# A change to a kernel

A Trainium2 kernel in raw Bass. Each change is traced through the code before it is run; then its result is given, and at the end why.

## The inputs

From the reference program:

~~~python
kernel_name = 'mk_early_fusion_d1_tok_img512_r4_25bf9b'
~~~

The reference program's inputs, by name, type and shape:

~~~text
x: float32 [64, 3, 224, 224]
txt: float32 [64, 32, 128]
L0_tok_conv_w: float32 [768, 128]
L0_tok_conv_b: float32 [128]
L0_tok_cls_token: float32 [1, 1, 128]
L0_tok_pos_embed: float32 [1, 197, 128]
L0_tok_ln1_w: float32 [4, 128]
L0_tok_ln1_b: float32 [4, 128]
L0_tok_qkv_w: float32 [4, 128, 384]
L0_tok_qkv_b: float32 [4, 384]
L0_tok_proj_w: float32 [4, 128, 128]
L0_tok_proj_b: float32 [4, 128]
L0_tok_ln2_w: float32 [4, 128]
L0_tok_ln2_b: float32 [4, 128]
L0_tok_fc1_w: float32 [4, 128, 256]
L0_tok_fc1_b: float32 [4, 256]
L0_tok_fc2_w: float32 [4, 256, 128]
L0_tok_fc2_b: float32 [4, 128]
L0_tok_norm_w: float32 [128]
L0_tok_norm_b: float32 [128]
L0_attn_ln_g: float32 [128]
L0_attn_ln_b: float32 [128]
L0_attn_W_proj: float32 [128, 256]
L0_attn_conv_w: float32 [128, 1, 4]
L0_attn_conv_b: float32 [128]
L0_attn_W_x: float32 [128, 64]
L0_attn_W_dt: float32 [32, 128]
L0_attn_b_dt: float32 [128]
L0_attn_A_log: float32 [128, 16]
L0_attn_D: float32 [128]
L0_ffn_W1: float32 [128, 128]
L0_ffn_b1: float32 [128]
L0_ffn_W2: float32 [128, 128]
L0_ffn_b2: float32 [128]
~~~

## The kernel

This version passes the check below. Parts that the changes do not touch are left out, as marked.

~~~python
from contextlib import ExitStack
import concourse.bass as bass
from concourse import mybir
F32 = mybir.dt.float32
BF16 = mybir.dt.bfloat16
ACT = mybir.ActivationFunctionType
ALU = mybir.AluOpType
AX = mybir.AxisListType
P = 128
ARENA = 33500
CREDIT = 3
def shift(u, d):
    q, par, lq = u
    n = par + d
    return (q + n // 2, n % 2, lq + n // 2)
def V(u, k=1, j=0):
    q, par = u[:2]
    return q * (2 * k) + ((par + CREDIT) * k + j + 1)
def VD(u, n):
    return u[0] * (16 * n) + 16 * n
def early_fusion(nc, x, txt, conv_w, conv_b, cls_token, pos_embed, ln1_w, ln1_b, qkv_w, qkv_b,
                 proj_w, proj_b, ln2_w, ln2_b, fc1_w, fc1_b, fc2_w, fc2_b, norm_w, norm_b,
                 m_ln_g, m_ln_b, m_W_proj, m_conv_w, m_conv_b, m_W_x, m_W_dt, m_b_dt, m_A_log, m_D,
                 f_W1, f_b1, f_W2, f_b2, out, scratch, debug=None):
    B, CH, IMG, _ = x.shape
    D = conv_w.shape[1]
    DEPTH = ln1_w.shape[0]
    NT = pos_embed.shape[1]
    PS = 16
    G = IMG // PS
    NP = G * G
    HEADS, HD = 8, D // 8
# ... lines 33 to 35 left out
    PAIRS = UNITS // 2
    TXT = txt.shape[1]
    S = NT + TXT
# ... lines 39 to 43 left out
    KT = (P, NT - P)
    SCALE = HD ** -0.5
    with ExitStack() as ctx:
# ... lines 47 to 49 left out
        def sem(name):
            if name not in sems:
                sems[name] = ctx.enter_context(nc.semaphore(name))
            return sems[name]
        def passed(eng):
            eng.sem_inc(sem("s_passed"), 1)
# ... lines 56 to 94 left out
        s_const = sem("s_const")
        s_init = sem("s_init")
        s_wl = sem("s_wl")
        s_xl = [sem("s_xl0"), sem("s_xl1")]
        s_posT = sem("s_posT")
        s_pose = sem("s_pose")
        s_emb = sem("s_emb")
        s_hemb = sem("s_hemb")
        NXL = 2 * 2 * CH
        with nc.Block() as block:
# ... lines 105 to 120 left out
            def _(sp):
                for half in range(2):
                    for c in range(CH):
                        r = (half * CH + c) * PS
                        src = conv_w.rearrange("(c i f j) n -> f c i j n", c=CH, i=PS, f=2)[half, c]
                        sp.dma_start(wconv[r:r + PS], src).then_inc(s_wl, 16)
# ... lines 127 to 130 left out
                def load(u):
                    q, par = u
                    for half in range(2):
                        for c in range(CH):
                            for b in range(2):
                                r = (half * CH + c) * PS
                                src = x[bass.ds(q * 4 + (par * 2 + b), 1), c].rearrange(
                                    "b (g i) w -> i (b g) w", i=PS)[:, :, 8 * half:]
                                dst = patches[r:r + PS, par, b].rearrange(
                                    "p (g w) -> p g w", w=IMG)[:, :, 0:IMG - 8 * half]
                                sp.dma_start(dst, src).then_inc(s_xl[par], 16)
                load((0, 0))
                load((0, 1))
                with sp.Fori(1, PAIRS) as q:
                    for par in range(2):
                        sp.wait_ge(s_emb, q * 2 + (par - 1))
                        passed(sp)
                        load((q, par))
            @block.tensor
            def _(pe):
# ... lines 151 to 154 left out
                with pe.Fori(0, PAIRS) as q:
                    for par in range(2):
                        pe.wait_ge(s_xl[par], VD((q, par), NXL))
# ... lines 158 to 164 left out
            def _(dve):
# ... lines 166 to 170 left out
                with dve.Fori(0, PAIRS) as q:
                    for par in range(2):
                        dve.wait_ge(s_emb, q * 2 + (par + 1))
                        dst = h[:, bass.ds(q * (2 * T2) + par * T2, T2)].rearrange("p (b n) -> p b n", n=NT)
                        dve.tensor_tensor(dst[:, :, 1:NT],
# ... lines 176 to 178 left out
        if debug == "embed":
            s_dbg = sem("s_dbg")
# ... lines 181 to 187 left out
        stack = carve(2, 2, HEADS * T2, dt=BF16)
        vaug = carve(2, 2 * 2 * HEADS * 2 * HD)
# ... lines 190 to 195 left out
        mparts = carve(2, 2, 32, dt=BF16)
        mrows = carve(2, NT + 1, dt=BF16)
        sq, rs, y = carve(T2), carve(T2), carve(T2)
        qk32 = carve(2, T2)
        res32 = carve(2, T2)
        parts = carve(3, 2, T2, dt=BF16)
        act = carve(2, T2)
        wqkv_raw = carve(3 * D)
        wqk_perm = carve(2, D)
        bqkv_row = carve(3 * D)
        bqk_perm = carve(2, D)
        wq_f, wk_f, wv_f = carve(D), carve(D), carve(D)
        wproj_pad = carve(2, D)
        wproj_raw = carve(D)
        wfc1_raw = carve(2 * D)
        wfc1_f = carve(2 * D)
        wfc2 = carve(2, D)
        vecs = carve(8)
        bias = carve(8)
        msel = carve(HG, P, dt=BF16)
        L1W, L1B, L2W, L2B, PB, F2B, F1B = 0, 1, 2, 3, 4, 5, 6
        QB, KB, VB, HB, OB = 0, 1, 2, 3, 5
        Q_TERMS = (0, 0, 0, 1, 1, 2)
        K_TERMS = (0, 1, 2, 0, 1, 0)
        NLD = 2 * len(Q_TERMS)
        KROWS = HD * len(Q_TERMS)
        NWL = 4 + 1 + 1 + 1 + 1 + 1 + 1 + 6 + 2
        vau = [vaug[:, p_, :].rearrange("p (b t h c) -> p b t h c", b=2, t=2, h=HEADS) for p_ in range(2)]
        for n_ in ("p_centered p_squared p_vared p_logged p_rstd p_normed p_qk_mm p_v_mm p_qk_out p_v_out "
                   "p_hi p_res p_mid p_lo t_projected t_added t_centered t_squared t_vared t_logged t_rstd "
                   "t_normed t_fc1 t_gelu t_fc2 t_done").split():
            sem(n_)
        for n_ in "a_scores a_max a_hi a_res a_mid a_lo a_mT a_mrows a_keys a_exp a_pv a_sums a_logsum a_rsum a_out".split():
            sem(n_)
        STEPS = 4
        PER = {"a_scores": 8, "a_max": 8, "a_keys": 8, "a_exp": 8}
        W = {n_: PER.get(n_, STEPS) if n_[:2] == "a_" else 1 for n_ in sems if n_[:2] in ("p_", "t_", "a_")}
        def credit(eng, names):
            for n_ in names.split():
# ... lines 235 to 241 stand in the diff
        s_bmm = sem("s_bmm")
        s_bias = sem("s_bias")
        s_zero = sem("s_zero")
        s_ones = sem("s_ones")
        s_sel = sem("s_sel")
        FOLDS, BMMS, BIASES = 8, 2, 4
# ... lines 248 to 284 stand in the diff
                    rnd((base + it, 1, it), prep=True, tail=True)
# ... lines 286 to 291 stand in the diff
        with nc.Block() as block:
            @block.sync
            def _(sp):
                def fold(L):
                    sp.wait_ge(s_zero, 5)
                    done(sp, "t_done", (L * PAIRS - 1, 1, 0))
                    pw = proj_w[bass.ds(L, 1)].rearrange("a (g i d) n -> (a i) d g n", g=2, i=HG)
                    for i in range(HG):
                        sp.dma_start(wproj_pad[32 * i:32 * i + HD], pw[i]).then_inc(s_wld, 16)
                    sp.dma_start(wqkv_raw, qkv_w[bass.ds(L, 1)].rearrange("a k n -> (a k) n")).then_inc(s_wld, 16)
                    sp.dma_start(bqkv_row[0:1], qkv_b[bass.ds(L, 1)]).then_inc(s_wld, 16)
                    sp.dma_start(wproj_raw, proj_w[bass.ds(L, 1)].rearrange("a k n -> (a k) n")).then_inc(s_wld, 16)
                    sp.dma_start(wfc1_raw, fc1_w[bass.ds(L, 1)].rearrange("a k n -> (a k) n")).then_inc(s_wld, 16)
                    f2 = fc2_w[bass.ds(L, 1)].rearrange("a (c k) n -> (a c) k n", c=2)
                    for c in range(2):
                        sp.dma_start(wfc2[:, c, :], f2[c]).then_inc(s_wld, 16)
                    for col, v in ((L1W, ln1_w), (L1B, ln1_b), (L2W, ln2_w), (L2B, ln2_b), (PB, proj_b), (F2B, fc2_b)):
                        sp.dma_start(vecs[:, col:col + 1], v[bass.ds(L, 1)].rearrange("a d -> d a")).then_inc(s_wld, 16)
                    f1b = fc1_b[bass.ds(L, 1)].rearrange("a (c d) -> c d a", c=2)
                    for c in range(2):
                        sp.dma_start(vecs[:, F1B + c:F1B + c + 1], f1b[c]).then_inc(s_wld, 16)
# ... lines 313 to 329 stand in the diff
                def rnd(u, prep, tail):
                    if prep:
                        move(shift(u, 1))
                layers(sp, fold, rnd, chain_only)
                sp.wait_ge(s_stacked[0], VD((DEPTH * PAIRS - 1, 0, 0), NLD))
                sp.wait_ge(s_stacked[1], VD((DEPTH * PAIRS - 1, 1, 0), NLD))
            @block.gpsimd
            def _(pool):
                credit(pool, "p_hi p_res p_mid p_lo")
                pool.memset(vaug, 1.0).then_inc(s_ones, 1)
                pool.memset(msel, 0.0).then_inc(s_sel, 1)
                pool.wait_ge(s_sel, 1)
                for part in range(3):
                    pool.affine_select(out=msel, in_=msel, compare_op=ALU.not_equal, fill=1.0,
                                       base=-HG * part, pattern=[[-1, HG], [0, P]],
                                       channel_multiplier=1).then_inc(s_sel, 1)
                    pool.wait_ge(s_sel, part + 2)
                def split(u):
# ... lines 348 to 354 stand in the diff
                    pool.tensor_tensor(res32, qk32, parts[:, 0], ALU.subtract).then_inc(sems["p_res"], 1)
                    done(pool, "p_res", u)
                    passed(pool)
                    pool.tensor_scalar(parts[:, 1], res32, 1.0, 0.0, ALU.mult, ALU.add).then_inc(sems["p_mid"], 1)
                    done(pool, "p_mid", u)
                    pool.tensor_tensor(parts[:, 2], res32, parts[:, 1], ALU.subtract).then_inc(sems["p_lo"], 1)
                def chain_only(u, what):
                    if what == "prep":
                        split(u)
                def rnd(u, prep, tail):
                    if prep:
                        split(shift(u, 1))
                layers(pool, lambda L: None, rnd, chain_only)
            @block.tensor
            def _(pe):
                credit(pe, "p_centered p_vared p_qk_mm p_v_mm t_projected t_centered t_vared t_fc1 t_fc2 "
                           "a_scores a_mT a_keys a_pv")
                pe.wait_ge(s_sel, 4)
                pe.wait_ge(s_ones, 1)
                pe.wait_ge(s_zero, 5)
                def fold(L):
                    pe.wait_ge(s_fold, L * FOLDS + FOLDS)
                    for col, w, b, ln in ((QB, wqk_perm[:, 0], bqk_perm[:, 0], L1B), (KB, wqk_perm[:, 1], bqk_perm[:, 1], L1B),
                                          (VB, wqkv_raw[:, 2 * D:3 * D], bqkv_row[:, 2 * D:3 * D], L1B),
                                          (HB, wfc1_raw[:, 0:D], None, L2B), (HB + 1, wfc1_raw[:, D:2 * D], None, L2B)):
                        last = pe.matmul(ps[:, 5, col:col + 1], w, vecs[:, ln:ln + 1], start=True, stop=b is None)
                        if b is not None:
                            last = pe.matmul(ps[:, 5, col:col + 1], b, e0[:, :], start=False, stop=True)
                    last.then_inc(s_bmm, 1)
                    pe.wait_ge(s_bias, L * BIASES + 3)
                    pe.matmul(ps[:, 6, 0:1], wproj_raw, bias[:, VB:VB + 1], start=True, stop=True).then_inc(s_bmm, 1)
                def chain(name, u, after):
                    par = u[1]
                    if name == "p_center":
                        done(pe, "t_done", shift(u, -3))
                        done(pe, "p_qk_out", shift(u, -1))
                        done(pe, "p_v_out", shift(u, -1))
                        if after is not None:
                            done(pe, "t_done", after)
# ... lines 394 to 408 left out
                    elif name == "t_proj":
# ... lines 410 to 412 left out
                        done(pe, "a_out", u, STEPS - 1)
# ... lines 414 to 432 left out
                def attend(name, u, i, t):
                    par = u[1]
                    b, g = divmod(i, 2)
                    ap = i % 2
                    qs = stack[0:KROWS, par, 0, :].rearrange("p (h n) -> p h n", h=HEADS)
                    ks = stack[0:KROWS, par, 1, :].rearrange("p (h n) -> p h n", h=HEADS)
                    if name == "scores":
                        if i == 0 and t == 0:
                            pe.wait_ge(s_stacked[par], VD(u, NLD))
                        done(pe, "a_max", u, 2 * i + t - 1)
                        for hh in range(HG):
                            last = pe.matmul(ps[0:KT[t], hh // 2, (hh % 2) * NT:(hh % 2 + 1) * NT],
                                             qs[:, HG * g + hh, b * NT + t * P:b * NT + t * P + KT[t]],
                                             ks[:, HG * g + hh, b * NT:(b + 1) * NT], start=True, stop=True)
                        last.then_inc(sems["a_scores"], 1)
                    elif name == "mrow":
                        done(pe, "a_lo", u, i)
                        done(pe, "a_mrows", u, i - 1)
                        for tt in range(2):
                            last = pe.matmul(ps[0:32, 7, tt * P:tt * P + KT[tt]], mparts[0:KT[tt], ap, tt, :],
                                             identb[0:KT[tt], 0:KT[tt]], start=True, stop=True)
                        last.then_inc(sems["a_mT"], 1)
                    elif name == "keys":
                        if t == 0:
                            done(pe, "a_mrows", u, i)
                        done(pe, "a_exp", u, 2 * i + t - 1)
                        for hh in range(HG):
                            o = ps[0:KT[t], 2 + hh // 2, (hh % 2) * NT:(hh % 2 + 1) * NT]
                            pe.matmul(o, ks[:, HG * g + hh, b * NT + t * P:b * NT + t * P + KT[t]],
                                      qs[:, HG * g + hh, b * NT:(b + 1) * NT], start=True, stop=False)
                            last = pe.matmul(o, msel[:, hh, 0:KT[t]], mrows[:, ap, 0:NT], start=False, stop=True)
                        last.then_inc(sems["a_keys"], 1)
                    elif name == "values":
                        done(pe, "a_exp", u, 2 * i + 1)
                        done(pe, "a_out", u, i - 1)
                        for t_ in range(2):
                            for hh in range(HG):
                                last = pe.matmul(ps[32 * hh:32 * hh + 32, 4, 0:NT], vau[par][0:KT[t_], b, t_, HG * g + hh, :],
                                                 probs[0:KT[t_], ap, t_, hh, :], start=(t_ == 0), stop=(t_ == 1))
                        last.then_inc(sems["a_pv"], 1)
# ... lines 473 to 487 stand in the diff
                           "a_exp a_logsum a_rsum")
                def fold(L):
                    exp_ln_tables()
                    sc.wait_ge(s_bias, L * BIASES + BIASES)
                def exp_ln_tables():
                    sc.preload_act_table_set("natural_log_exp_and_others")
                def rstd(pre, u):
                    done(sc, pre + "_vared", u)
                    sc.activation(rs, ps[:, 6, 0:T2], ACT.Ln, bias=eps_col[:, :]).then_inc(sems[pre + "_logged"], 1)
                    done(sc, pre + "_logged", u)
                    sc.activation(rs, rs, ACT.Exp, scale=-0.5).then_inc(sems[pre + "_rstd"], 1)
                def chain(name, u):
                    if name == "p_center" or name == "t_center":
                        pre = name[0]
                        done(sc, pre + "_centered", u)
                        sc.activation(sq, ps[:, 5, 0:T2], ACT.Square).then_inc(sems[pre + "_squared"], 1)
                    elif name == "p_var" or name == "t_var":
                        rstd(name[0], u)
                    elif name == "p_qk":
                        done(sc, "p_qk_mm", u)
                        done(sc, "p_lo", shift(u, -1))
                        sc.activation(qk32[:, 0, :], ps[:, 5, 0:T2], ACT.Identity, bias=bias[:, QB:QB + 1], scale=SCALE)
                        sc.activation(qk32[:, 1, :], ps[:, 6, 0:T2], ACT.Identity, bias=bias[:, KB:KB + 1]).then_inc(sems["p_qk_out"], 1)
                    elif name == "t_fc1":
                        done(sc, "t_fc1", u)
                        sc.activation(act[:, 0, :], ps[:, 5, 0:T2], ACT.Gelu, bias=bias[:, HB:HB + 1])
                        sc.activation(act[:, 1, :], ps[:, 6, 0:T2], ACT.Gelu, bias=bias[:, HB + 1:HB + 2]).then_inc(sems["t_gelu"], 1)
                        exp_ln_tables()
                def attend(name, u, i, t):
                    ap = i % 2
                    if name == "keys":
                        done(sc, "a_keys", u, 2 * i + t)
                        done(sc, "a_pv", u, i - 2)
                        sc.activation(probs[0:KT[t], ap, t].rearrange("p (a b) n -> p a (b n)", a=2),
                                      ps[0:KT[t], 2:4, 0:2 * NT], ACT.Exp).then_inc(sems["a_exp"], 1)
                    elif name == "values":
                        done(sc, "a_sums", u, i)
                        done(sc, "a_out", u, i - 2)
                        sc.activation(rsum[:, ap], sums[:, ap], ACT.Ln).then_inc(sems["a_logsum"], 1)
                        done(sc, "a_logsum", u, i)
                        sc.activation(rsum[:, ap], rsum[:, ap], ACT.Exp, scale=-1.0).then_inc(sems["a_rsum"], 1)
# ... lines 529 to 543 stand in the diff
                for z in (negmax, mparts, mrows):
                    dve.memset(z, 0.0).then_inc(s_zero, 1)
                dve.memset(wproj_pad, 0.0).then_inc(s_zero, 1)
                dve.memset(bqkv_row, 0.0).then_inc(s_zero, 1)
                def fold(L):
                    dve.wait_ge(s_wld, L * (16 * NWL) + 16 * NWL)
                    for s_ in range(2):
                        dve.tensor_copy(wqk_perm[:, s_].rearrange("p (d h) -> p d h", h=HEADS),
                                        wqkv_raw[:, s_ * D:(s_ + 1) * D].rearrange("p (h d) -> p d h", h=HEADS)).then_inc(s_fold, 1)
                        dve.tensor_copy(bqk_perm[:, s_].rearrange("p (d h) -> p d h", h=HEADS),
                                        bqkv_row[:, s_ * D:(s_ + 1) * D].rearrange("p (h d) -> p d h", h=HEADS)).then_inc(s_fold, 1)
                    dve.wait_ge(s_fold, L * FOLDS + 4)
                    for dst, src, ln in ((wq_f, wqk_perm[:, 0], L1W), (wk_f, wqk_perm[:, 1], L1W),
                                         (wv_f, wqkv_raw[:, 2 * D:3 * D], L1W), (wfc1_f, wfc1_raw, L2W)):
                        dve.tensor_scalar(dst, src, vecs[:, ln:ln + 1], None, ALU.mult).then_inc(s_fold, 1)
                    dve.wait_ge(s_bmm, L * BMMS + 1)
                    dve.tensor_scalar(bias[:, QB:QB + 1], ps[:, 5, QB:QB + 1], SCALE, None, ALU.mult).then_inc(s_bias, 1)
                    dve.tensor_copy(bias[:, KB:VB + 1], ps[:, 5, KB:VB + 1]).then_inc(s_bias, 1)
                    dve.tensor_tensor(bias[:, HB:HB + 2], ps[:, 5, HB:HB + 2], vecs[:, F1B:F1B + 2], ALU.add).then_inc(s_bias, 1)
                    dve.wait_ge(s_bmm, L * BMMS + 2)
                    dve.tensor_tensor(bias[:, OB:OB + 1], ps[:, 6, 0:1], vecs[:, PB:PB + 1], ALU.add).then_inc(s_bias, 1)
                    dve.wait_ge(s_bias, L * BIASES + BIASES)
                def chain(name, u):
                    par = u[1]
                    if name == "p_var" or name == "t_var":
                        pre = name[0]
                        done(dve, pre + "_rstd", u)
                        dve.tensor_tensor(y, ps[:, 5, 0:T2], rs, ALU.mult).then_inc(sems[pre + "_normed"], 1)
                    elif name == "p_v":
                        done(dve, "p_v_mm", u)
                        done(dve, "a_pv", shift(u, -2), STEPS - 1)
                        for t in range(2):
                            src = ps[0:KT[t], 5, :].rearrange("p (b t h c) -> p b t h c", b=2, t=2, h=HEADS)[:, :, t]
                            for b in range(2):
                                last = dve.tensor_copy(vau[par][0:KT[t], b, t, :, 0:HD], src[:, b])
                        last.then_inc(sems["p_v_out"], 1)
                    elif name == "t_proj":
                        done(dve, "t_projected", u)
                        dve.scalar_tensor_tensor(hu(u), ps[:, 5, 0:T2], bias[:, OB:OB + 1], hu(u), ALU.add, ALU.add).then_inc(sems["t_added"], 1)
                    elif name == "t_fc2":
                        done(dve, "t_fc2", u)
                        dve.scalar_tensor_tensor(hu(u), ps[:, 5, 0:T2], vecs[:, F2B:F2B + 1], hu(u), ALU.add, ALU.add).then_inc(sems["t_done"], 1)
                def attend(name, u, i, t):
                    par = u[1]
                    b, g = divmod(i, 2)
                    ap = i % 2
                    mp = mparts[:, ap]
                    if name == "scores":
                        done(dve, "a_scores", u, 2 * i + t)
                        dve.tensor_reduce(negmax[0:KT[t], ap, t], ps[0:KT[t], 0:2, 0:2 * NT].rearrange(
                            "p a (b n) -> p a b n", b=2), AX.X, ALU.max, negate=True).then_inc(sems["a_max"], 1)
                    elif name == "max":
                        done(dve, "a_max", u, 2 * i + 1)
                        done(dve, "a_mT", u, i - 2)
                        dve.tensor_copy(mp[:, :, 0:HG], negmax[:, ap]).then_inc(sems["a_hi"], 1)
                        done(dve, "a_hi", u, i)
                        dve.tensor_tensor(negres[:, ap], negmax[:, ap], mp[:, :, 0:HG], ALU.subtract).then_inc(sems["a_res"], 1)
                        done(dve, "a_res", u, i)
                        dve.tensor_copy(mp[:, :, HG:2 * HG], negres[:, ap]).then_inc(sems["a_mid"], 1)
                        done(dve, "a_mid", u, i)
                        dve.tensor_tensor(mp[:, :, 2 * HG:3 * HG], negres[:, ap], mp[:, :, HG:2 * HG], ALU.subtract).then_inc(sems["a_lo"], 1)
                    elif name == "mrow":
                        done(dve, "a_mT", u, i)
                        done(dve, "a_keys", u, 2 * (i - 2) + 1)
                        dve.tensor_copy(mrows[0:32, ap, 0:NT], ps[0:32, 7, 0:NT]).then_inc(sems["a_mrows"], 1)
                    elif name == "values":
                        done(dve, "a_pv", u, i)
                        done(dve, "a_logsum", u, i - 2)
                        passed(dve)
                        dve.stream_shuffle(sums[:, ap], ps[:, 4, 0:NT], [HD + k % HD for k in range(32)]).then_inc(sems["a_sums"], 1)
                        done(dve, "a_rsum", u, i)
                        done(dve, "t_projected", shift(u, -2))
                        dve.tensor_tensor(onorm[:, par, g, b * NT:(b + 1) * NT], ps[:, 4, 0:NT], rsum[:, ap], ALU.mult).then_inc(sems["a_out"], 1)
# ... lines 617 to 631 stand in the diff
                @block.sync
                def _(sp):
                    sp.dma_start(out, h[:, :]).then_inc(s_dbg, 16)
                    sp.wait_ge(s_dbg, 16)
            return
        at[0] = 0
        txt_rows = carve(2, D)
        hc, skip, yn, zz = carve(S2), carve(S2), carve(S2), carve(S2)
        sq3, rs3 = carve(S2), carve(S2)
        PADW = TAPS - 1
        xpad = carve(2, S + 2 * PADW)
        cv = carve(2, S2)
        ex, op, lg = carve(2 * S2), carve(2 * S2), carve(2 * S2)
        lz = carve(S2)
        dbc = carve(2, S2)
        bres = carve(2, S2)
        uu = carve(2, 2, S2)
        delta = carve(2, 2, S2)
        du = carve(2, 2, S2)
        bcs = carve(2, 2, S2, dt=BF16)
        zg = carve(2, S2)
        res = carve(2, S2)
        decay = carve(2, 2, S2)
        brep = carve(2, 2, S2)
        inp = carve(2, 2, S2)
        state = carve(2, 2, S2)
        prod = carve(2, 2, S2)
        h1, gl, fo = carve(S2), carve(S2), carve(S2)
        rows = carve(2 * 2, D)
        wp_raw, wp_f = carve(2 * D), carve(2 * D)
        wx_pad = carve(D)
        wdt_pad = carve(D)
        w1_raw, w2_raw, w1T, w2T = carve(D), carve(D), carve(D), carve(D)
        diagD = carve(D)
        amat = carve(NS)
        alog = carve(NS)
        mvec = carve(16)
        taps = carve(TAPS)
        bxz = carve(2)
        bsel = carve(2 * NS, P, dt=BF16)
        NW, NB, LG, LB, CB, DTB, DV, B1, B2 = range(9)
        for n_ in ("n_centered n_squared n_vared n_logged n_rstd n_scaled n_normed n_txt n_txt_out "
# ... lines 674 to 679 left out
            sem(n_)
            W[n_] = 2 * TAPS if n_ == "conv_step" else 1
        for n_ in "m_b m_brep m_inp m_c m_decay m_scan m_prod m_sum".split():
            sem(n_)
            W[n_] = NS
        s_txt = [sem("s_txt0"), sem("s_txt1")]
        s_stored = [sem("s_stored0"), sem("s_stored1")]
        s_w3, s_set, s_set2, s_mm3, s_ev3, s_neg = (sem(n_) for n_ in "s_w3 s_set s_set2 s_mm3 s_ev3 s_neg".split())
        PRE = ("n_center", "n_var", "txt", "k_center", "k_var", "g_center", "g_var", "xz", "conv", "z1", "su1", "z2",
               "su2", "z3", "su3", "dbc", "split", "dt", "sd1", "sd2", "sd3", "du")
        POST = ("gate", "f_center", "f_var", "f_1", "f_2", "f_T")
        def ticks3(pre, post):
            chain = (list(POST) if post else []) + (list(PRE) if pre else [])
            yield "start", 0
            for n in range(NS):
                yield "ahead", n + 1
                yield "step", n
                for c in chain[:2]:
                    yield c, 0
                chain = chain[2:]
            assert not chain
        def fusion(eng, rnd, chain_only, at_block=lambda: None):
            first, last = (0, 0, 0), (PAIRS - 1, 1, PAIRS - 1)
            chain_only(first, "pre")
            rnd(first, pre=True, post=False)
            with eng.Fori(0, PAIRS - 1) as it:
                at_block()
                rnd((it, 1, it), pre=True, post=True)
                rnd((it + 1, 0, it + 1), pre=True, post=True)
            at_block()
            rnd(last, pre=False, post=True)
            chain_only(last, "post")
# ... lines 712 to 715 left out
        with nc.Block() as block:
            @block.sync
            def _(sp):
                sp.wait_ge(s_set, 7)
                def put(dst, src):
                    sp.dma_start(dst, src).then_inc(s_w3, 16)
# ... lines 722 to 733 left out
                def load_txt(u):
                    q, par = u[:2]
                    done(sp, "n_txt", shift(u, -2))
                    src = txt[bass.ds(q * 4 + 2 * par, 2)].rearrange("b n d -> (b n) d")
                    sp.dma_start(txt_rows[0:2 * TXT, par, :], src).then_inc(s_txt[par], 16)
# ... lines 739 to 745 left out
                def chain_only(u, what):
# ... lines 747 to 750 left out
                def rnd(u, pre, post):
# ... lines 752 to 755 left out
                fusion(sp, rnd, chain_only)
                for par in range(2):
                    sp.wait_ge(s_stored[par], VD((PAIRS - 1, par, 0), 2))
            @block.gpsimd
            def _(pool):
# ... lines 761 to 773 left out
                def chain(name, u):
                    par = u[1]
                    if name in ("su1", "sd1"):
                        pre = name[:2]
                        done(pool, pre + "_exp", u)
                        passed(pool)
# ... lines 780 to 785 left out
                    elif name == "split":
# ... lines 787 to 789 left out
                        passed(pool)
# ... lines 791 to 794 left out
                        passed(pool)
# ... lines 796 to 799 left out
                        passed(pool)
# ... lines 801 to 810 left out
                def chain_only(u, what):
                    for name in (PRE if what == "pre" else POST):
                        chain(name, u)
                def rnd(u, pre, post):
                    for name, n in ticks3(pre, post):
                        if name == "start":
                            inputs(u, 0)
                        elif name == "ahead" and n < NS:
                            inputs(u, n)
                        elif name in PRE:
                            chain(name, shift(u, 1))
                fusion(pool, rnd, chain_only)
            @block.tensor
            def _(pe):
# ... lines 825 to 834 left out
                def center_of(src, pre):
                    pe.matmul(ps[:, 6, 0:src.shape[-1]], center[:, :], src, start=True, stop=True).then_inc(sems[pre + "_centered"], 1)
# ... lines 837 to 839 left out
                def chain(name, u, after=None):
# ... lines 841 to 847 left out
                    elif name == "txt":
                        pe.wait_ge(s_txt[par], VD(u, 1))
# ... lines 850 to 921 left out
                def chain_only(u, what):
                    for name in (PRE if what == "pre" else POST):
                        chain(name, u, u)
                def rnd(u, pre, post):
                    for name, n in ticks3(pre, post):
# ... lines 927 to 929 left out
                        elif name == "ahead":
# ... lines 931 to 936 left out
                        elif name in PRE:
                            chain(name, shift(u, 1))
                        else:
                            chain(name, shift(u, -1), u)
                fusion(pe, rnd, chain_only)
            @block.scalar
            def _(sc):
# ... lines 944 to 946 left out
                def exp_ln_tables():
                    sc.preload_act_table_set("natural_log_exp_and_others")
                exp_ln_tables()
# ... lines 950 to 966 left out
                def exp_neg_abs(dst, src, pre, u):
                    sc.activation(dst, src, ACT.Abs).then_inc(sems[pre + "_abs"], 1)
                    done(sc, pre + "_abs", u)
                    sc.activation(dst, dst, ACT.Exp, scale=-1.0).then_inc(sems[pre + "_exp"], 1)
                def chain(name, u):
# ... lines 972 to 1008 left out
                    elif name == "f_1":
                        done(sc, "f_mm1", u)
                        sc.activation(gl, ps[:, 6, 0:S2], ACT.Gelu, bias=mvec[:, B1:B1 + 1]).then_inc(sems["f_gelu"], 1)
                        exp_ln_tables()
                    elif name == "f_T":
                        done(sc, "f_T", u)
                        pu = shift(u, -1)
                        sc.wait_ge(s_stored[pu[1]], VD(pu, 2))
# ... lines 1017 to 1032 left out
                def chain_only(u, what):
                    for name in (PRE if what == "pre" else POST):
                        chain(name, u)
                def rnd(u, pre, post):
                    for name, n in ticks3(pre, post):
                        if name == "start" or (name == "ahead" and n < NS):
                            rep_b(u, n)
                            decays(u, n)
                        elif name in PRE:
                            chain(name, shift(u, 1))
                        elif name in POST:
                            chain(name, shift(u, -1))
                fusion(sc, rnd, chain_only, exp_ln_tables)
            @block.vector
            def _(dve):
# ... lines 1048 to 1056 left out
                def conv(u):
# ... lines 1058 to 1060 left out
                    for k in range(TAPS):
                        for v, off in ((vf, k), (vb, 2 * PADW - k)):
                            src = xpad[:, :, off:off + S]
                            if k == 0:
                                dve.tensor_scalar(v, src, taps[:, 0:1], mvec[:, CB:CB + 1], ALU.mult, ALU.add).then_inc(sems["conv_step"], 1)
                            else:
                                done(dve, "conv_step", u, j - 2)
                                dve.scalar_tensor_tensor(v, src, taps[:, k:k + 1], v, ALU.mult, ALU.add).then_inc(sems["conv_step"], 1)
                            j += 1
                def chain(name, u):
# ... lines 1071 to 1104 left out
                    elif name in ("su3", "sd3"):
                        pre = name[:2]
                        done(dve, pre + "_cor", u)
                        if pre == "su":
                            done(dve, "m_sum", shift(u, -2), 0)
                            dst = uu[:, par]
                        else:
                            done(dve, "m_decay", shift(u, -2), NS - 1)
                            dst = delta[:, par]
                        dve.scalar_tensor_tensor(flat(dst), flat(cv), 0.0, lg, ALU.max, ALU.add).then_inc(sems[pre + "_out"], 1)
# ... lines 1115 to 1131 left out
                def chain_only(u, what):
                    for name in (PRE if what == "pre" else POST):
                        chain(name, u)
                def rnd(u, pre, post):
                    for name, n in ticks3(pre, post):
                        if name == "step":
                            step(u, n)
                        elif name in PRE:
                            chain(name, shift(u, 1))
                        elif name in POST:
                            chain(name, shift(u, -1))
                fusion(dve, rnd, chain_only)
# ... lines 1144 to 1149 left out
def kernel(**inputs):
    import numpy as _np
    import concourse.bacc as _bacc
    from concourse.bass_utils import run_bass_kernel_spmd as _run
# ... lines 1154 to 1161 left out
    scratch = nc.dram_tensor("scratch", (2, 3, 2, dim, 2 * tokens), BF16, kind="Internal").ap()
    early_fusion(nc, *args, out, scratch)
    r = _run(nc, [arrays], core_ids=[0])
    return r.results[0]["out_0"]
~~~

## The check

Each version is built for the chip and then run in the instruction-level simulator with its race detector on. The run must end, and the outputs must be finite and agree with the reference within bounds. A version can fail by a data race, a semaphore race, a deadlock, NaN or inf, wrong values, a read of memory that it has not written, or a refusal by the build. The simulator fills memory that was never written with NaN and refuses most reads of bytes that still belong to an earlier tile.

## Change 1, to the kernel above

~~~diff
--- before.py
+++ after.py
@@ -235,7 +235,6 @@
                 eng.sem_inc(sems[n_], CREDIT * W[n_])
         def done(eng, name, u, j=0):
             eng.wait_ge(sems[name], V(u, W[name], j))
-        s_parted = [sem("s_parted0"), sem("s_parted1")]
         s_stacked = [sem("s_stacked0"), sem("s_stacked1")]
         s_wld = sem("s_wld")
         s_fold = sem("s_fold")
@@ -248,37 +247,40 @@
         def ticks(prep, tail):
             chain = (["p_center", "p_var", "p_qk", "p_v"] if prep else []) + (
                 ["t_proj", "t_center", "t_var", "t_fc1", "t_fc2"] if tail else [])
-            yield "scores", 0, 0
-            yield "scores", 0, 1
-            yield "max", 0, 0
-            yield "mrow", 0, 0
+            def link(i=STEPS):
+                if chain and (prep or i > 0):
+                    yield chain.pop(0), 0, 0, 0
             for i in range(STEPS):
-                if i + 1 < STEPS:
-                    yield "scores", i + 1, 0
-                yield "keys", i, 0
-                if chain:
-                    yield chain.pop(0), 0, 0
-                if i + 1 < STEPS:
-                    yield "scores", i + 1, 1
-                    yield "max", i + 1, 0
-                yield "keys", i, 1
-                if chain:
-                    yield chain.pop(0), 0, 0
-                if i + 1 < STEPS:
-                    yield "mrow", i + 1, 0
-                if i > 0:
-                    yield "values", i - 1, 0
-                if chain:
-                    yield chain.pop(0), 0, 0
-            yield "values", STEPS - 1, 0
-            for c in chain:
-                yield c, 0, 0
-        def layers(eng, fold, rnd, chain_only, at_block=lambda: None):
+                ahead = (0, i + 1) if i + 1 < STEPS else (1, 0) if prep else None
+                behind = (0, i - 1) if i > 0 else (-1, STEPS - 1) if tail else None
+                if ahead:
+                    yield "scores", *ahead, 0
+                yield "keys", 0, i, 0
+                yield from link(i)
+                if ahead:
+                    yield "scores", *ahead, 1
+                    yield "max", *ahead, 0
+                yield "keys", 0, i, 1
+                yield from link(i)
+                if behind:
+                    yield "values", *behind, 0
+                if ahead:
+                    yield "mrow", *ahead, 0
+                if i % 2 == 1:
+                    yield from link()
+            yield from ((c, 0, 0, 0) for c in chain)
+        def begin():
+            yield "scores", 0, 0, 0
+            yield "scores", 0, 0, 1
+            yield "max", 0, 0, 0
+            yield "mrow", 0, 0, 0
+        def layers(eng, fold, rnd, chain_only, run=lambda u, steps: None, at_block=lambda: None):
             with eng.Fori(0, DEPTH) as L:
                 base = L * PAIRS
                 fold(L)
                 first, last = (base, 0, 0), (base + (PAIRS - 1), 1, PAIRS - 1)
                 chain_only(first, "prep")
+                run(first, begin())
                 rnd(first, prep=True, tail=False)
                 with eng.Fori(0, PAIRS - 1) as it:
                     at_block()
@@ -286,6 +288,7 @@
                     rnd((base + it + 1, 0, it + 1), prep=True, tail=True)
                 at_block()
                 rnd(last, prep=False, tail=True)
+                run(last, (("values", 0, STEPS - 1, 0),))
                 chain_only(last, "tail")
         PREP = ("p_center", "p_var", "p_qk", "p_v")
         TAIL = ("t_proj", "t_center", "t_var", "t_fc1", "t_fc2")
@@ -313,17 +316,12 @@
                 def move(u):
                     par = u[1]
                     done(sp, "p_lo", u)
-                    sp.dma_start(scratch[par].rearrange("a s p n -> p (a s) n"),
-                                 parts_flat).then_inc(s_parted[par], 16)
-                    sp.wait_ge(s_parted[par], VD(u, 1))
-                    passed(sp)
                     done(sp, "a_keys", shift(u, -2), 7)
                     passed(sp)
                     for side, terms in ((0, Q_TERMS), (1, K_TERMS)):
                         for t, part in enumerate(terms):
-                            src = scratch[par, part, side].rearrange("(d h) n -> d (h n)", h=HEADS)
-                            sp.dma_start(stack[t * HD:(t + 1) * HD, par, side, :], src).then_inc(s_stacked[par], 16)
-                parts_flat = parts.rearrange("p a s n -> p (a s) n")
+                            dst = stack[t * HD:(t + 1) * HD, par, side, :].rearrange("d (h n) -> d h n", h=HEADS)
+                            sp.dma_start(dst, parts[:, part, side, :]).then_inc(s_stacked[par], 16)
                 def chain_only(u, what):
                     if what == "prep":
                         move(u)
@@ -348,7 +346,7 @@
                     par = u[1]
                     done(pool, "p_qk_out", u)
                     pu = shift(u, -1)
-                    pool.wait_ge(s_parted[pu[1]], VD(pu, 1))
+                    pool.wait_ge(s_stacked[pu[1]], VD(pu, NLD))
                     passed(pool)
                     pool.tensor_scalar(parts[:, 0], qk32, 1.0, 0.0, ALU.mult, ALU.add).then_inc(sems["p_hi"], 1)
                     done(pool, "p_hi", u)
@@ -473,15 +471,18 @@
                 def chain_only(u, what):
                     for name in (PREP if what == "prep" else TAIL):
                         chain(name, u, shift(u, -1) if what == "prep" else u)
+                def run(u, steps):
+                    for name, d, i, t in steps:
+                        attend(name, shift(u, d), i, t)
                 def rnd(u, prep, tail):
-                    for name, i, t in ticks(prep, tail):
+                    for name, d, i, t in ticks(prep, tail):
                         if name in PREP:
                             chain(name, shift(u, 1), None)
                         elif name in TAIL:
                             chain(name, shift(u, -1), shift(u, 1) if prep else u)
                         else:
-                            attend(name, u, i, t)
-                layers(pe, fold, rnd, chain_only)
+                            attend(name, shift(u, d), i, t)
+                layers(pe, fold, rnd, chain_only, run)
             @block.scalar
             def _(sc):
                 credit(sc, "p_squared p_logged p_rstd p_qk_out t_squared t_logged t_rstd t_gelu "
@@ -529,15 +530,18 @@
                 def chain_only(u, what):
                     for name in (PREP if what == "prep" else TAIL):
                         chain(name, u)
+                def run(u, steps):
+                    for name, d, i, t in steps:
+                        attend(name, shift(u, d), i, t)
                 def rnd(u, prep, tail):
-                    for name, i, t in ticks(prep, tail):
+                    for name, d, i, t in ticks(prep, tail):
                         if name in PREP:
                             chain(name, shift(u, 1))
                         elif name in TAIL:
                             chain(name, shift(u, -1))
                         else:
-                            attend(name, u, i, t)
-                layers(sc, fold, rnd, chain_only, exp_ln_tables)
+                            attend(name, shift(u, d), i, t)
+                layers(sc, fold, rnd, chain_only, run, exp_ln_tables)
             @block.vector
             def _(dve):
                 credit(dve, "p_normed p_v_out t_added t_normed t_done a_max a_hi a_res a_mid a_lo a_mrows a_sums a_out")
@@ -617,15 +621,18 @@
                 def chain_only(u, what):
                     for name in (PREP if what == "prep" else TAIL):
                         chain(name, u)
+                def run(u, steps):
+                    for name, d, i, t in steps:
+                        attend(name, shift(u, d), i, t)
                 def rnd(u, prep, tail):
-                    for name, i, t in ticks(prep, tail):
+                    for name, d, i, t in ticks(prep, tail):
                         if name in PREP:
                             chain(name, shift(u, 1))
                         elif name in TAIL:
                             chain(name, shift(u, -1))
                         else:
-                            attend(name, u, i, t)
-                layers(dve, fold, rnd, chain_only)
+                            attend(name, shift(u, d), i, t)
+                layers(dve, fold, rnd, chain_only, run)
         if debug == "layers":
             s_dbg = sem("s_dbg")
             with nc.Block() as block:
~~~

### Trace

1. The diff in order.
 - `s_parted` is removed.
 - `ticks` now yields four fields (name, unit offset d, i, t). Step 0 of the next unit moves into this round, and values 3 of this unit moves into the next. `link` hands out the chain.
 - `begin()` supplies the four opening ticks. `layers` gains `run`, called after `chain_only(first, "prep")` and before `chain_only(last, "tail")`.
 - `move`: the trip through DRAM `scratch` goes away, and `parts` is copied by DMA straight to `stack`.
 - The Pool `split` waits on `s_stacked` in place of `s_parted`.
 - PE, ACT and DVE define `run` and apply `shift(u, d)`. Banks in play: 0-1 scores, 2-3 keys, 4 values, 5-6 chain, 7 mrow.

2. Ticks by hand, middle round (chain of 9).
 - i=0: scores(0,1)t0, keys 0 t0, p_center, scores t1, max(0,1), keys 0 t1, p_var, values(-1,3), mrow(0,1).
 - i=1: scores(0,2), keys 1, p_qk, max 2, p_v, values(0,0), mrow 2, t_proj.
 - i=2: scores 3, t_center, t_var, values 1, mrow 3.
 - i=3: scores(1,0), keys 3, t_fc1, max(1,0), t_fc2, values 2, mrow(1,0). The chain is empty.

 First round: 4 prep links, and `behind` is None at i=0. Last round: `prep or i > 0` blocks links at i=0, then t_proj and t_center at i=1, t_var at its end, t_fc1 and t_fc2 at i=2. No step is lost: begin supplies step 0 of the first unit and the final `run` supplies values 3 of the last.

3. Do the offsets give correct counts? `V(u,k,j)` is linear over units. For k=4, j=-1 equals the prior unit's step 3. For k=8, j=-3 equals its index 5. From (it,1), d=1 gives (it+1,0) and d=-1 gives (it,0). From (it+1,0), d=-1 gives (it,1). The `base` part is carried by q. Counts agree, and each compute semaphore still rises in unit and step order on its one engine.

4. Deadlock on scores(1,0)? PE waits `pe.wait_ge(s_stacked[par], VD(u, NLD))` for unit u+1 at i=3. That needs SP `move(u+1)`, which needs `p_lo(u+1)` and `a_keys(u-1,7)`. p_lo comes from Pool after `p_qk_out`, produced in tick p_qk at i=1. `a_keys(u-1,7)` is from the previous round. Pool waits for `s_stacked` of unit u, moved one round earlier. All lie before i=3 on PE. At the layer's start, `chain_only(first, "prep")` precedes `begin()`, so p_qk has been issued. No cycle.

5. Banks 0-1 and the max path. scores(1,0)t0 waits `a_max` at j=-1, which is index 7 of u, so the DVE has finished reading. `negmax[ap=0]` is overwritten after max(0,2), whose two readers are waited for through `a_hi` and `a_res`. PE mrow waits `a_mrows(u,3)` for bank 7. Ordered, and every awaited tick is earlier.

6. keys and values across the boundary. keys(0) of u on ACT writes `probs[ap=0]` after `a_pv(u,-2)`, i.e. u-1 step 2, done at the previous i=3. keys(1) writes ap=1 after `a_pv(u-1,3)`; PE issues values(-1,3) at the end of i=0, before keys 1. Bank 4 is rewritten by values(-1,3) after `a_out(u-1,2)`, and by values(0,0) after `a_out(u-1,3)`. `sums` is guarded by `a_logsum(i-2)` and `rsum` by `a_out(i-2)`, both continuous over the boundary.

7. Is `vau` overwritten while values(-1,3) still reads it? p_v of u+1 uses the parity of u-1. The DVE line `done(dve, "a_pv", shift(u, -2), STEPS - 1)` waits for a_pv(u-1,3), and PE issues that at i=0, before p_v at i=1. Ordered, no cycle.

8. Who shows PE that `vau` of u is written before values(0,0)? In a prep round, p_center of u+1 has `done(pe, "p_v_out", shift(u, -1))`, which is u, at i=0. The last round has no p_center. There, however, u's p_v ran in the preceding round, whose t_proj received `after = shift(u, 1)`, and the last round's t_proj receives `after = u` and precedes values(0,0) at i=1. What t_proj does with `after` is in lines left out. t_proj rewrites bank 5, which p_v's copy reads, so a p_v_out wait belongs there; its position before values 0 is the same as before.

9. onorm. values(-1,3) writes parity of u-1 after `t_projected` of u-3, long past. values(0,0) writes parity of u after t_projected(u-2), which ran at i=1 of round u-1. PE's t_proj(u-1) waits `a_out(u-1, STEPS - 1)`, produced at i=0 of this round, before t_proj at the end of i=1. In the last round t_proj sits at the first link of i=1, still later. That explains the guard in `link`. In the tail, `run(values 3)` precedes chain_only's t_proj.

10. Chain banks 5-6: the chain order within and across rounds is unchanged, and p_center(u+1) waits t_done(u-2), whose tail ran in round u-1. The ACT table: Gelu is followed by `exp_ln_tables()` before any later Exp or Ln on that in-order stream. Fine in the new positions too.

11. The DMA mapping. Formerly stack row d, block h received scratch row d*8+h. Now dst is (16, 8, T2) over one row's contiguous HEADS*T2, src is (128, T2). Element order d,h,n against p,n gives p = d*8+h: the same values. Is it legal? Both take partitions from dim 0 only, as the Trainium skill's DMA page requires, with later dims inside a row. Dtypes are both BF16, so there is no cast on SP, and outermost 16 and 128 give k = 16. The shapes differ in rank. The DMA page mentions copies whose two sides' dims are split differently, though DRAM to DRAM; whether the builder insists on equal shapes is not printed. This stays a residual risk. Runs of T2 elements are contiguous, so descriptors are few.

12. Data ordering of `parts`. SP's `done(sp, "p_lo", u)` covers parts 2, and Pool itself waited p_hi and p_mid before issuing p_lo, so all three parts have landed. Overwrite: `pool.wait_ge(s_stacked[pu[1]], VD(pu, NLD))` takes all 12*16 = 192 increments of the prior unit, so every read of `parts` has ended. First trip: pu=(-1,1), VD = -192+192 = 0, passes at once. At layer L it needs L*PAIRS*192, exactly the pairs issued.

13. Semaphore race on s_stacked: can move(u+2) add before a waiter of u passes? SP issues it after p_lo(u+2), which follows Pool's own wait for u in split(u+1), and after a_keys(u,7), which follows PE's wait. `passed(sp)` stays after the second wait. The removed `s_parted` wait guarded only scratch, which no printed line touches now. `stack` writes wait a_keys(u-1,7), and all scores of u-1 precede that on PE.

14. Weighing. The riskiest new access is the direct DMA from `parts`, closed against Pool's rewrite by the full-count s_stacked wait, and the early scores(1,0), closed by PE's s_stacked and a_max waits. No ordering fault was found. What remains is builder acceptance of the differing DMA shapes and the hidden t_proj wait. The forecast is a pass.

Verdict before the run: it passes the check (chance of passing: 84 in 100).

### Result

The version passed the check.

## Why change 1 passed

A near version deadlocked:

~~~text
DeadlockException: Deadlock detected!
simulate(): machine quiescent with 14 timeline(s) still parked — deadlock:
  Core 0: PE waits for DVE, DVE waits for PE.
  The program has branches, so an instruction said to be still to come may never run.
  Core 0: PE is stuck at I-1527 (Matmult, kernel.py:413): a_out (Sem150) is 135 and must be >= 136. DVE I-2368 (TensorTensor, kernel.py:620) adds 1 on each pass of its loop, and DVE is stuck in that loop at I-2774; 15 more instructions would add to it.
[cut]
~~~

From that version to this one:

~~~diff
--- before.py
+++ after.py
@@ -248,6 +248,6 @@
             chain = (["p_center", "p_var", "p_qk", "p_v"] if prep else []) + (
                 ["t_proj", "t_center", "t_var", "t_fc1", "t_fc2"] if tail else [])
-            def link():
-                if chain:
+            def link(i=STEPS):
+                if chain and (prep or i > 0):
                     yield chain.pop(0), 0, 0, 0
             for i in range(STEPS):
@@ -257,10 +257,10 @@
                     yield "scores", *ahead, 0
                 yield "keys", 0, i, 0
-                yield from link()
+                yield from link(i)
                 if ahead:
                     yield "scores", *ahead, 1
                     yield "max", *ahead, 0
                 yield "keys", 0, i, 1
-                yield from link()
+                yield from link(i)
                 if behind:
                     yield "values", *behind, 0
~~~

The new order defers `values` for step 3 of each unit except a layer's last into the next round. That is the tightest spot. PE's `t_proj` for that unit waits `done(pe, "a_out", u, STEPS - 1)`, and `a_out` for step 3 comes only from the deferred `values`. So `t_proj` must be yielded after `yield "values", *behind, 0` at i=0.

With prep, four prep links stand ahead of `t_proj`, which falls at the end of i=1. In the last round the chain holds only the tail, and `if chain and (prep or i > 0)` keeps both i=0 links empty. `t_proj` then comes at the first link of i=1.

The near version had `if chain`. Its last round popped `t_proj` between the two keys ticks of i=0, before `values`. PE waited for `a_out` >= 136; it stood at 135. From V, 136 = 8*15 + 3*4 + 3 + 1: pair 15, parity 0, step 3. If `PAIRS` is 16, which no printed line states, that is the next-to-last unit of the first layer, one step short. The DVE follows the same ticks, so it likely parked at I-2774 on `done(dve, "t_projected", u)`, ahead of its own `values`; the message does not name that wait.

The rule comes from the code and the message: each engine issues its ticks in order, so a wait must not precede, in that order, the tick that leads to its increment. No chip run is shown.

The trace in hindsight. Step 9 decided it: `a_out` of step 3 is produced at i=0, `t_proj` comes at i=1, and it gives this as the reason for the guard in `link`.

Step 8 is false where it says the place "before values 0 is the same as before". In the last round `t_proj` moved from the first link of i=0 to the first link of i=1. In middle rounds it went from ahead of `values` 0 to behind it. The hidden `after` wait in `t_proj` was a guess from left-out lines; the pass shows no race there in the simulator.

Step 11's doubt is settled for this build: a (16, 8, T2) destination with a (128, T2) source was accepted and gave right values.

To carry over. When a software pipeline defers a step into the next round, list the first and last rounds separately, where part of the chain is absent, and check that every consumer tick still comes after the deferred producer on each engine.
